# A change to a kernel

A Trainium2 kernel in Tile for eight cores. Each change is traced through the code before it is run; then its result is given, and at the end why.

## The inputs

From the reference program:

~~~python
kernel_name = 'mk_xattn_ffn_d1_seqx_r2_80f759'
_drawn_inputs = setup_float32
def setup_float32(seed: int=0):
    np.random.seed(seed)
    _w = jnp.asarray
    def _rec_inputs():
        import jax
        import jax.numpy as jnp
        _rk = jax.random.key(0)
        x = -0.000125 + 0.9999 * jax.random.normal(jax.random.fold_in(_rk, 1), (8, 100, 512), jnp.float32)
        _lenS = 100 - jax.random.randint(jax.random.fold_in(_rk, 7), (8,), 0, max(1, 100 // 4) + 1, jnp.int32)
        _lenS2 = 722 - jax.random.randint(jax.random.fold_in(_rk, 8), (8,), 0, max(1, 722 // 4) + 1, jnp.int32)
        _ctx_1024P = jax.random.normal(jax.random.fold_in(_rk, 11), (8, 16, 512), jnp.float32)
        _ctx_1024c = jax.random.dirichlet(jax.random.fold_in(_rk, 511), 0.3 * jnp.ones((16,), jnp.float32), (8, 722))
        _ctx_1024t = jnp.einsum('bsk,bkd->bsd', _ctx_1024c, _ctx_1024P)
        _ctx_1024t = _ctx_1024t * jax.lax.rsqrt(jnp.mean(jnp.square(_ctx_1024t)) + 1e-12) * 0.953939
        ctx_1024 = -1.78809e-06 + 0.0312453 * (_ctx_1024t + 0.3 * jax.random.normal(jax.random.fold_in(_rk, 611), (8, 722, 512), jnp.float32))
        return (x, ctx_1024)
    x, ctx_1024 = _rec_inputs()
    def _L0_xattn_setup():
        import jax, jax.numpy as jnp
        import numpy as np
        E, T, H, F = (16, 1024, 512, 2048)
        key = jax.random.key(0)
        kx, k1, k2, k3 = jax.random.split(key, 4)
        s = 1.0 / np.sqrt(H)
        return {'x': jax.random.normal(kx, (E, T, H), dtype=jnp.float32), 'w1': jax.random.normal(k1, (E, F, H), dtype=jnp.float32) * s, 'v1': jax.random.normal(k2, (E, F, H), dtype=jnp.float32) * s, 'w2': jax.random.normal(k3, (E, F, H), dtype=jnp.float32) * s}
    _L0_xattn_all = _L0_xattn_setup()
    _L0_xattn_in = {k: v for k, v in _L0_xattn_all.items() if k in ()}
    del _L0_xattn_all
    def _L0_ffn_setup():
        import jax, jax.numpy as jnp
        import numpy as np
        B, S, D, F, E = (2, 1024, 512, 1024, 16)
        key = jax.random.key(0)
        k = jax.random.split(key, 4)
        scale1 = float(np.sqrt(2.0 / D))
        scale2 = float(np.sqrt(2.0 / F))
        return {'h': jax.random.normal(k[0], (B, S, D), dtype=jnp.float32), 'router_w': jax.random.normal(k[1], (D, E), dtype=jnp.float32) * (1.0 / np.sqrt(D)), 'w1': jax.random.normal(k[2], (E, D, F), dtype=jnp.float32) * scale1, 'b1': jnp.zeros((E, F), dtype=jnp.float32), 'w2': jax.random.normal(k[3], (E, F, D), dtype=jnp.float32) * scale2, 'b2': jnp.zeros((E, D), dtype=jnp.float32)}
    _L0_ffn_all = _L0_ffn_setup()
    _L0_ffn_in = {k: v for k, v in _L0_ffn_all.items() if k in ('router_w', 'w1', 'b1', 'w2', 'b2')}
    del _L0_ffn_all
    return {'x': x, 'ctx_1024': ctx_1024, 'L0_ffn_router_w': _L0_ffn_in['router_w'], 'L0_ffn_w1': _L0_ffn_in['w1'], 'L0_ffn_b1': _L0_ffn_in['b1'], 'L0_ffn_w2': _L0_ffn_in['w2'], 'L0_ffn_b2': _L0_ffn_in['b2']}
def setup_float32(seed=0):
    import zlib
    import numpy as np
    out = dict(_drawn_inputs(seed))
    spreads = {'L0_ffn_b1': (0.0, 0.416), 'L0_ffn_b2': (0.0, 0.407)}
    factors = {}
    for name, (base, spread) in spreads.items():
        noise = np.random.default_rng([zlib.crc32(name.encode()), seed]).standard_normal(out[name].shape)
        drawn = base * np.exp(spread * noise) if base else spread * noise
        out[name] = jnp.asarray(drawn.astype(out[name].dtype))
    for name, factor in factors.items():
        out[name] = (out[name] * factor).astype(out[name].dtype)
    return out
def setup_inputs():
    return {k: jnp.asarray(v).astype(jnp.bfloat16) for k, v in setup_float32(0).items()}
~~~

## The kernel

This version passes the check below.

~~~python
import concourse.bass as bass
from concourse import mybir
BF = mybir.dt.bfloat16
F32 = mybir.dt.float32
U32 = mybir.dt.uint32
I32 = mybir.dt.int32
ACT = mybir.ActivationFunctionType
ALU = mybir.AluOpType
AX = mybir.AxisListType
ET = mybir.EngineType
G = [list(range(8))]
MESH = ("core_a", "core_b", "hbm")
T, D, S, E, F = 100, 512, 722, 16, 1024
NB = 8
CAP = 256
W = CAP - 2
XW = T + E + 1
def input_shard_spec():
    return {
        "x": (MESH, None, None),
        "ctx_1024": (MESH, None, None),
        "L0_ffn_w1": (MESH, None, None),
        "L0_ffn_b1": (MESH, None),
        "L0_ffn_w2": (MESH, None, None),
    }
def kernel(tc, ins, outs):
    nc = tc.nc
    x, ctx = ins["x"], ins["ctx_1024"]
    rw, w1, b1 = ins["L0_ffn_router_w"], ins["L0_ffn_w1"], ins["L0_ffn_b1"]
    w2, b2 = ins["L0_ffn_w2"], ins["L0_ffn_b2"]
    out = outs[0]
    SB = [min(128, S - 128 * j) for j in range(6)]
    PE, AC, DV = ET.PE, ET.Activation, ET.DVE
    with tc.sbuf_pool(name="sb", bufs=1) as pool, tc.psum_pool(name="ps", bufs=1) as psp, \
            tc.manual_schedule(engines={PE, AC, DV, ET.Pool}):
        def sb(shape, dt, name):
            return pool.tile(shape, dt, name=name)
        def ps(shape, dt, name, bank):
            return psp.tile(shape, dt, name=name, tag=f"b{bank}")
        x_sb = sb([T, D], BF, "x_sb")
        nc.sync.dma_start(out=x_sb[:], in_=x[0])
        xw = sb([128, 4, XW], BF, "xw")
        ctx_sb = sb([128, 6, D], BF, "ctx_sb")
        cf = ctx[0]
        nc.vector.memset(xw[:, :, T + E:], 1.0)
        nc.scalar.dma_start(out=ctx_sb[:, 0:2, :], in_=cf[0:256].rearrange("(q p) d -> p q d", p=128))
        nc.sync.dma_start(out=ctx_sb[:, 2:4, :], in_=cf[256:512].rearrange("(q p) d -> p q d", p=128))
        nc.scalar.dma_start(out=ctx_sb[:, 4, :], in_=cf[512:640])
        nc.sync.dma_start(out=ctx_sb[0:82, 5, :], in_=cf[640:722])
        nc.sync.dma_start(out=xw[:, :, T:T + E], in_=rw[:, :].rearrange("(k p) e -> p k e", p=128))
        w1_sb = sb([128, 2, 4, F], BF, "w1_sb")
        w2_sb = sb([128, 2, 8, D], BF, "w2_sb")
        b1_sb = sb([128, 2, F], BF, "b1_sb")
        b2_sb = sb([128, D], BF, "b2_sb")
        zero = sb([128, 512], BF, "zero")
        nc.vector.memset(zero[:], 0.0)
        ones = sb([128, CAP], BF, "ones")
        nc.vector.memset(ones[:], 1.0)
        ones32 = sb([T, 128], F32, "ones32")
        nc.vector.memset(ones32[:], 1.0)
        mhalf = sb([T, 1], F32, "mhalf")
        nc.vector.memset(mhalf[:], -0.5)
        qinc = sb([128, 2 * NB + 1], F32, "qinc")
        nc.vector.memset(qinc[:, 0:1], 1.0)
        qs = sb([128, NB], F32, "qs")
        nc.vector.memset(qs[:], 0.0)
        ohT = sb([128, T], BF, "ohT")
        nc.vector.memset(ohT[:], 0.0)
        nc.vector.memset(b2_sb[:], 0.0)
        ctxT = sb([128, 6, 4, 128], BF, "ctxT")
        nc.vector.memset(ctxT[:, 5, :, SB[5]:], 0.0)
        warm_in = sb([128, 1], F32, "warm_in")
        nc.vector.memset(warm_in[:], 0.0)
        dummy = sb([128, 1], F32, "dummy")
        nc.scalar.activation(out=dummy[:], in_=warm_in[:], func=ACT.Gelu_apprx_tanh)
        ident = sb([128, 128], BF, "ident")
        nc.gpsimd.affine_select(out=ident[:], in_=ones[:, :128], pattern=[[-1, 128]], compare_op=ALU.is_equal,
                                fill=0.0, base=0, channel_multiplier=1)
        tri = sb([T, T], BF, "tri")
        nc.gpsimd.affine_select(out=tri[:], in_=ones[:T, :T], pattern=[[1, T]], compare_op=ALU.is_gt,
                                fill=0.0, base=0, channel_multiplier=-1)
        iota_i = sb([128, CAP], I32, "iota_i")
        xall = [sb([128, NB, 256], BF, f"xall{i}") for i in range(2)]
        for i in range(2):
            nc.sync.dma_start(out=xall[i][96:].rearrange("p (a b) f -> p a (b f)", a=4), in_=zero[96:].unsqueeze(1).to_broadcast([32, 4, 512]))
        for e in range(2):
            for i in range(2):
                nc.sync.dma_start(out=w1_sb[:, e, :, i * 512:(i + 1) * 512],
                                  in_=w1[e, :, i * 512:(i + 1) * 512].rearrange("(k p) f -> p k f", p=128))
        iota0 = sb([T, E], F32, "iota0")
        iotab = sb([128, CAP], BF, "iotab")
        def pool_setup():
            nc.gpsimd.iota(iota_i[:], pattern=[[1, CAP]], base=0, channel_multiplier=0)
            nc.gpsimd.tensor_copy(iota0[:], iota_i[:T, :E])
            nc.gpsimd.tensor_scalar(out=iotab[:], in0=iota_i[:], scalar1=1.0, scalar2=None, op0=ALU.add)
            nc.gpsimd.memset(iotab[:, W:], -1.0)
        pool_setup()
        def ln_stats(srcs, name):
            st = sb([T, len(srcs), 6], F32, name + "_st")
            for i, src in enumerate(srcs):
                nc.vector.bn_stats(out=st[:, i], in_=src)
            mv = sb([T, 2], F32, name + "_mv")
            nc.vector.bn_aggr(out=mv[:], in_=st[:].rearrange("p a b -> p (a b)"))
            ve = sb([T, 1], F32, name + "_ve")
            nc.vector.tensor_scalar(out=ve[:], in0=mv[:, 1:2], scalar1=1e-5, scalar2=None, op0=ALU.add)
            rstd = sb([T, 1], F32, name + "_rstd")
            pw = nc.gpsimd.tensor_tensor(out=rstd[:], in0=ve[:], in1=mhalf[:], op=ALU.pow)
            nm = sb([T, 1], F32, name + "_nm")
            nc.vector.tensor_scalar(out=nm[:], in0=mv[:, 0:1], scalar1=-1.0, scalar2=None, op0=ALU.mult)
            return mv, rstd, nm, pw
        def warm(n, bank, cols=256):
            z = ps([128, cols], F32, "z", bank)
            for _ in range(n):
                nc.tensor.matmul(z[:], lhsT=zero[:, :128], rhs=zero[:, :cols], start=True, stop=True)
        warm(10, 7)
        xT_ps = ps([128, 4, T], BF, "xT_ps", 3)
        for k in range(4):
            nc.tensor.transpose(xT_ps[:, k], x_sb[:, k * 128:(k + 1) * 128], ident[:T, :T])
        nc.scalar.copy(xw[:, :, :T], xT_ps[:])
        mv1, rstd1, nm1, pw1 = ln_stats([x_sb[:]], "l1")
        with tc.issue_after(pw1.ins):
            nc.gpsimd.memset(b1_sb[:], 0.0)
        nc.sync.dma_start(out=b1_sb[0:1], in_=b1[:, :].rearrange("(o e) f -> o e f", o=1))
        dg = sb([T, 2, T], F32, "dg")
        nc.vector.tensor_scalar(out=dg[:, 0], in0=ident[:T, :T], scalar1=nm1[:], scalar2=None, op0=ALU.mult)
        mc = sb([128, 2 * T], F32, "mc")
        csn = sb([T, E], F32, "csn")
        x1_ps = [ps([128, 2, XW], F32, f"x1_ps{p}", (4, 5, 3)[p]) for p in range(2)]
        t32 = sb([128, 6, T], F32, "t32")
        g32 = sb([128, 6, T], F32, "g32")
        h = sb([128, 6, T], BF, "h")
        c32 = sb([128, 6, E + 1], F32, "c32")
        chl = sb([128, 6, 2, E + 1], BF, "chl")
        def ctx_t(j, copy):
            n = SB[j]
            tp = ps([128, 4, 128], BF, "tp", j % 3)
            for k in range(4):
                nc.tensor.transpose(tp[:, k, :n], ctx_sb[:n, j, k * 128:(k + 1) * 128], ident[:n, :n])
            copy(ctxT[:, j, :, :n], tp[:, :, :n])
        def mm1(j):
            for k in range(4):
                nc.tensor.matmul(x1_ps[j // 2][:, j % 2], lhsT=ctxT[:, j, k], rhs=xw[:, k], start=(k == 0), stop=(k == 3))
        def act1(p, eng):
            xp, s = x1_ps[p], slice(2 * p, 2 * p + 2)
            for i in range(2):
                nc.vector.scalar_tensor_tensor(out=t32[:, 2 * p + i], in0=mc[:, :T], scalar=xp[:, i, T + E:], in1=xp[:, i, :T],
                                               op0=ALU.mult, op1=ALU.add)
            mrb = mc[:, T:2 * T].unsqueeze(1).to_broadcast([128, 2, T])
            nc.vector.tensor_tensor(out=t32[:, s], in0=t32[:, s], in1=mrb, op=ALU.mult)
            nc.scalar.copy(c32[:, s], xp[:, :, T:])
            nc.scalar.copy(chl[:, s, 0], xp[:, :, T:])
            nc.scalar.activation(out=g32[:, s], in_=t32[:, s], func=ACT.Gelu_apprx_tanh)
            nc.gpsimd.tensor_tensor(out=chl[:, s, 1], in0=c32[:, s], in1=chl[:, s, 0], op=ALU.subtract)
            eng.tensor_tensor(out=h[:, s], in0=t32[:, s], in1=g32[:, s], op=ALU.mult)
        def mm2(p):
            for i in range(2):
                j, n = 2 * p + i, SB[2 * p + i]
                for l in range(2):
                    nc.tensor.matmul(lg_ps, lhsT=h[:n, j], rhs=chl[:n, j, l], start=False, stop=(j == 5 and l == 1))
                for a in range(2):
                    nc.tensor.matmul(x2_ps[a], lhsT=h[:n, j], rhs=ctx_sb[:n, j, a * 256:(a + 1) * 256], start=False, stop=(j == 5))
        vcopy, scopy = nc.vector.tensor_copy, nc.scalar.copy
        nc.vector.tensor_scalar(out=dg[:, 1], in0=ident[:T, :T], scalar1=rstd1[:], scalar2=None, op0=ALU.mult)
        ctx_t(0, scopy)
        ctx_t(1, vcopy)
        ctx_t(2, scopy)
        mc_ps = ps([128, 2 * T], F32, "mc_ps", 3)
        nc.tensor.matmul(mc_ps[:], lhsT=ones32[:], rhs=dg[:], start=True, stop=True)
        nc.vector.tensor_copy(mc[:], mc_ps[:])
        mm1(0)
        mm1(1)
        ctx_t(3, scopy)
        ctx_t(4, scopy)
        mm1(2)
        ctx_t(5, scopy)
        act1(0, nc.gpsimd)
        mm1(3)
        act1(1, nc.gpsimd)
        cs_ps = ps([T, E], F32, "cs_ps", 6)
        for k in range(4):
            nc.tensor.matmul(cs_ps[:], lhsT=ones[:, :T], rhs=xw[:, k, T:T + E], start=(k == 0), stop=(k == 3))
        x2a_ps = ps([T, 256], F32, "x2a_ps", 0)
        x2b_ps = ps([T, 256], F32, "x2b_ps", 7)
        x2_ps = (x2a_ps[:], x2b_ps[:])
        for a in range(2):
            nc.tensor.matmul(x2_ps[a], lhsT=ident[:T, :T], rhs=x_sb[:, a * 256:(a + 1) * 256], start=True, stop=False)
        x1_ps.append(ps([128, 2, XW], F32, "x1_ps2", 3))
        mm1(4)
        mm1(5)
        lg_ps = ps([T, E + 1], F32, "lg_ps", 4)[:]
        for k in range(4):
            nc.tensor.matmul(lg_ps, lhsT=xw[:, k, :T], rhs=xw[:, k, T:], start=(k == 0), stop=False)
        act1(2, nc.vector)
        nc.scalar.activation(out=dummy[:], in_=warm_in[:], func=ACT.Gelu)
        nc.vector.tensor_scalar(out=csn[:], in0=cs_ps[:], scalar1=-1.0 / D, scalar2=None, op0=ALU.mult)
        mm2(0)
        mm2(1)
        mm2(2)
        oall = sb([T, 2, NB], BF, "oall")
        with tc.collective(replica_groups=G, shared_outs=[oall[:], xall[0][:T], xall[1][:T]], sems=3, stream="o") as cc:
            nm2 = sb([T, 1], F32, "nm2")
            nc.vector.tensor_scalar(out=nm2[:], in0=lg_ps[:, E:], scalar1=-1.0 / D, scalar2=None, op0=ALU.mult)
            lg = sb([T, E], F32, "lg")
            nc.vector.scalar_tensor_tensor(out=lg[:], in0=csn[:], scalar=lg_ps[:, E:], in1=lg_ps[:, :E], op0=ALU.mult, op1=ALU.add)
            sq = sb([T, 256], BF, "sq")
            ss = sb([T, 2], F32, "ss")
            for a in range(2):
                nc.scalar.activation(out=sq[:], in_=x2_ps[a], func=ACT.Square, bias=nm2[:], accum_out=ss[:, a:a + 1])
            mx = sb([T, 8], F32, "mx")
            nc.vector.max(mx[:], lg[:])
            mi = sb([T, 8], U32, "mi")
            nc.vector.max_index(mi[:], mx[:], lg[:])
            mif = sb([T, 1], F32, "mif")
            nc.vector.tensor_copy(mif[:], mi[:, 0:1])
            oh = sb([T, E], BF, "oh")
            nc.vector.tensor_scalar(out=oh[:], in0=iota0[:], scalar1=mif[:], scalar2=None, op0=ALU.is_equal)
            var2 = sb([T, 1], F32, "var2")
            nc.vector.tensor_tensor(out=var2[:], in0=ss[:, 0:1], in1=ss[:, 1:2], op=ALU.add)
            nc.vector.tensor_scalar(out=var2[:], in0=var2[:], scalar1=1.0 / D, scalar2=1e-5, op0=ALU.mult, op1=ALU.add)
            incs = [cc.remote_dma_broadcast_einops(oall[:], oh[:].rearrange("p (s e) -> p s e", s=8), remote_sem=cc.sems[0],
                                                   rearrange="R p S e -> S p e R")]
            rstd2 = sb([T, 1], F32, "rstd2")
            nc.gpsimd.tensor_tensor(out=rstd2[:], in0=var2[:], in1=mhalf[:], op=ALU.pow)
            shift = sb([T, 1], F32, "shift")
            nc.vector.tensor_tensor(out=shift[:], in0=nm2[:], in1=rstd2[:], op=ALU.mult)
            xn2 = [sb([T, 256], BF, f"xn2{i}") for i in range(2)]
            nc.scalar.activation(out=xn2[0][:], in_=x2_ps[0], func=ACT.Identity, scale=rstd2[:], bias=shift[:])
            nc.vector.tensor_scalar(out=xn2[1][:], in0=x2_ps[1], scalar1=nm2[:], scalar2=rstd2[:],
                                    op0=ALU.add, op1=ALU.mult)
            for i in range(2):
                incs.append(cc.remote_dma_broadcast_einops(xall[i][:T], xn2[i][:], remote_sem=cc.sems[1 + i],
                                                           repeat="R p f -> S p R f"))
            for s, inc, dst in zip(cc.sems, incs, (oall[:], xall[0][:T], xall[1][:T])):
                cc.wait_inc(s, inc, acquire=[dst])
            sent = cc.last_trigger
        for i in range(2):
            for e in range(2):
                dma = nc.sync.dma_start(out=w2_sb[:, e, i * 4:(i + 1) * 4],
                                        in_=w2[e, i * 512:(i + 1) * 512].rearrange("(k p) f -> p k f", p=128))
                tc.add_manual_dep(dma.ins, sent.ins.name,
                                  mybir.DependencyInfo(mybir.DependencyClass.Sync, mybir.DependencyReason.DATA),
                                  reason="the tokens leave first")
        nc.sync.dma_start(out=b2_sb[0:E, :], in_=b2[:, :])
        pieces = ((0, 1), (2,), (3,))
        part = [sb([128, NB, len(p), T], BF, f"part{i}") for i, p in enumerate(pieces)]
        yr = [sb([128, NB, len(p), T], BF, f"yr{i}") for i, p in enumerate(pieces)]
        fall = [sb([T, NB, 256], BF, f"fall{i}") for i in range(2)]
        fin = [sb([T, 256], BF, f"fin{i}") for i in range(2)]
        with tc.collective(replica_groups=G, shared_outs=[t[:] for t in yr + fall], sems=5, stream="r") as cc:
            z = sb([T, 1], F32, "z")
            nc.vector.tensor_scalar(out=z[:], in0=mx[:, 0:1], scalar1=rstd2[:], scalar2=0.5, op0=ALU.mult, op1=ALU.mult)
            th = sb([T, 1], F32, "th")
            nc.scalar.activation(out=th[:], in_=z[:], func=ACT.Tanh)
            x2 = sb([T, D], F32, "x2")
            for a in range(2):
                nc.scalar.copy(x2[:, a * 256:(a + 1) * 256], x2_ps[a])
            gate = sb([T, 1], F32, "gate")
            nc.vector.tensor_scalar(out=gate[:], in0=th[:], scalar1=0.5, scalar2=0.5, op0=ALU.mult, op1=ALU.add)
            warm(9, 6, 512)
            oflat = oall[:].rearrange("p e b -> p (e b)")
            pc_ps = ps([128, 2, 2 * NB], F32, "pc_ps", 7)
            nc.tensor.matmul(pc_ps[:, 1], lhsT=ones[:T, :128], rhs=oflat, start=True, stop=True)
            nc.tensor.matmul(pc_ps[:T, 0], lhsT=tri[:], rhs=oflat, start=True, stop=True)
            ohT_ps = ps([E, T], BF, "ohT_ps", 6)
            nc.tensor.transpose(ohT_ps[:], oh[:], ident[:T, :T])
            nc.scalar.copy(ohT[:E], ohT_ps[:])
            bb_ps = ps([T, D], F32, "bb_ps", 5)
            nc.tensor.matmul(bb_ps[:], lhsT=ohT[:], rhs=b2_sb[:], start=True, stop=True)
            nc.vector.tensor_tensor_scan(out=qinc[:, 1:], data0=ones[:, :2 * NB], data1=pc_ps[:, 1], initial=1.0,
                                         op0=ALU.mult, op1=ALU.add)
            cn = sb([1, 3], F32, "cn")
            nc.gpsimd.tensor_scalar(out=cn[:, 0:2], in0=qinc[0:1, NB::NB], scalar1=-1.0, scalar2=float(W), op0=ALU.add, op1=ALU.min)
            nc.gpsimd.tensor_tensor(out=cn[:, 2:3], in0=cn[:, 1:2], in1=cn[:, 0:1], op=ALU.subtract)
            ci = sb([1, 4], I32, "ci")
            nc.gpsimd.tensor_scalar(out=ci[:, 0:3], in0=cn[:], scalar1=1.0, scalar2=None, op0=ALU.max)
            nc.gpsimd.tensor_copy(ci[:, 3:4], cn[:, 0:1])
            q = sb([T, 2 * NB], F32, "q")
            nc.vector.tensor_tensor(out=q[:], in0=pc_ps[:T, 0], in1=qinc[:T, :2 * NB], op=ALU.add)
            nc.vector.tensor_tensor(out=q[:], in0=q[:], in1=oflat, op=ALU.mult)
            nc.vector.tensor_tensor(out=qs[:T], in0=q[:, :NB], in1=q[:, NB:], op=ALU.add)
            P = sb([128, NB, CAP], BF, "P")
            for b in range(NB):
                nc.vector.tensor_scalar(out=P[:, b], in0=iotab[:], scalar1=qs[:, b:b + 1], scalar2=None, op0=ALU.is_equal)
            def widths(engine, et, *cols):
                return [nc.values_load(ci[0:1, c:c + 1], engines=[et], min_val=0, max_val=CAP,
                                       skip_runtime_bounds_check_because="clamped to the slots in use") for c in cols]
            aA, aB = widths(nc.scalar, AC, 0, 2)
            asr = [nc.scalar.shape_register(i) for i in range(4)]
            nc.scalar.move_shape(asr, [[(1, aA), (CAP, 2)], [(1, aA)], [(1, aB), (CAP, 2)], [(1, aA), (2 * CAP, 2)]])
            (off,) = widths(nc.vector, DV, 3)
            res = sb([T, D], F32, "res")
            nc.vector.scalar_tensor_tensor(out=res[:], in0=bb_ps[:], scalar=gate[:], in1=x2[:], op0=ALU.mult, op1=ALU.add)
            PT = sb([128, 2, NB, T], BF, "PT")
            def slots_to_tokens(m):
                pt = ps([128, NB, T], BF, "pt", m)
                for b in range(NB):
                    nc.tensor.transpose(pt[:, b], P[:T, b, m * 128:(m + 1) * 128], ident[:T, :T])
                nc.vector.tensor_copy(PT[:, m], pt[:])
            xs = [sb([128, 4, CAP], BF, f"xs{e}") for e in range(2)]
            gps = [ps([128, 2 * CAP], F32, f"gp{k}", (2, 3, 4, 7)[k]) for k in range(4)]
            for k in range(4):
                nc.tensor.matmul(gps[k][:], lhsT=zero[:, :128], rhs=zero[:], start=True, stop=True)
            nA, nAB, nB = widths(nc.tensor, PE, 0, 1, 2)
            sr = [nc.tensor.shape_register(i) for i in range(3)]
            nc.tensor.move_shape(sr, [[(1, nA)], [(1, nB)], [(1, nAB)]])
            for k in range(4):
                gp = gps[k]
                gd = gp[:, :CAP].shape_from_register(sr[2])
                for b in range(NB):
                    nc.tensor.matmul(gd, lhsT=xall[k // 2][:, b, (k % 2) * 128:(k % 2 + 1) * 128],
                                     rhs=P[:, b].shape_from_register(sr[2]), start=(b == 0), stop=(b == NB - 1))
                nc.scalar.activation(out=xs[0][:, k].shape_from_register(asr[1]), in_=gp[:, :CAP].shape_from_register(asr[1]), func=ACT.Copy)
                nc.vector.tensor_copy(xs[1][:, k], gp[:, bass.ds(off, CAP)])
            slots_to_tokens(0)
            slots_to_tokens(1)
            hT = [sb([128, 8, CAP], BF, f"hT{e}") for e in range(2)]
            for e in range(2):
                for c2 in range(4):
                    hp = ps([128, 2, CAP], F32, "hp", (5, 6, 0, 1)[c2])
                    for i in range(2):
                        c = 2 * c2 + i
                        hd = hp[:, i].shape_from_register(sr[e])
                        nc.tensor.matmul(hd, lhsT=b1_sb[:, e, c * 128:(c + 1) * 128],
                                         rhs=ones[:].shape_from_register(sr[e]), start=True, stop=False)
                        for k in range(4):
                            nc.tensor.matmul(hd, lhsT=w1_sb[:, e, k, c * 128:(c + 1) * 128],
                                             rhs=xs[e][:, k].shape_from_register(sr[e]), start=False, stop=(k == 3))
                    nc.scalar.activation(out=hT[e][:, 2 * c2:2 * c2 + 2].shape_from_register(asr[2 * e]),
                                         in_=hp[:].shape_from_register(asr[2 * e]), func=ACT.Gelu)
            ysb = sb([128, 2, 4, 128], BF, "ysb")
            yT = sb([128, 4, 2 * CAP], BF, "yT")
            def stage2(c):
                ya = ps([128, CAP], F32, "ya", (5, 6)[c % 2])
                yb = gps[c]
                for e, y in enumerate((ya, yb)):
                    yd = y[:, :CAP].shape_from_register(sr[e])
                    for k in range(8):
                        nc.tensor.matmul(yd, lhsT=w2_sb[:, e, k, c * 128:(c + 1) * 128],
                                         rhs=hT[e][:, k].shape_from_register(sr[e]), start=(k == 0), stop=(k == 7))
                nc.scalar.activation(out=yT[:, c, :CAP].shape_from_register(asr[1]), in_=ya[:].shape_from_register(asr[1]), func=ACT.Copy)
                nc.vector.tensor_copy(yT[:, c, bass.ds(off, CAP)], yb[:, :CAP])
            def y_rows(c):
                tp = ps([128, 2, 128], BF, "typ", c % 2)
                for m in range(2):
                    nc.tensor.transpose(tp[:, m], yT[:, c, m * 128:(m + 1) * 128], ident[:])
                scopy(ysb[:, :, c], tp[:])
            def ungather(c):
                i, j = (0, c) if c < 2 else (c - 1, 0)
                for g in range(2):
                    up = ps([128, 4, T], F32, "up", ((2, 3), (4, 5), (6, 2), (3, 4))[c][g])
                    for m in range(2):
                        nc.tensor.matmul(up[:], lhsT=ysb[:, m, c], rhs=PT[:, m, 4 * g:4 * g + 4], start=(m == 0), stop=(m == 1))
                    (vcopy if g else scopy)(part[i][:, 4 * g:4 * g + 4, j], up[:])
            stage2(0)
            stage2(1)
            y_rows(0)
            stage2(2)
            y_rows(1)
            ungather(0)
            stage2(3)
            y_rows(2)
            ungather(1)
            y_rows(3)
            ungather(2)
            ungather(3)
            for i in range(3):
                inc = cc.remote_dma_broadcast_einops(yr[i][:].rearrange("p r c t -> p r (c t)"),
                                                     part[i][:].rearrange("p s c t -> p s (c t)"),
                                                     remote_sem=cc.sems[i], rearrange="R p S f -> S p R f")
                cc.wait_inc(cc.sems[i], inc, acquire=[yr[i][:]])
            for i, p in enumerate(pieces):
                sm = ps([T, len(p), 128], F32, "sm", (7, 0, 1)[i])
                for j in range(len(p)):
                    for b in range(NB):
                        nc.tensor.matmul(sm[:, j], lhsT=yr[i][:, b, j], rhs=ident[:], start=(b == 0), stop=(b == NB - 1))
                lo, hi, H = p[0] * 128, (p[-1] + 1) * 128, p[0] // 2
                nc.vector.scalar_tensor_tensor(out=fin[H][:, lo - 256 * H:hi - 256 * H], in0=sm[:].rearrange("t c d -> t (c d)"),
                                               scalar=gate[:], in1=res[:, lo:hi], op0=ALU.mult, op1=ALU.add)
                if i != 1:
                    inc = cc.remote_dma_broadcast_einops(fall[H][:], fin[H][:], remote_sem=cc.sems[3 + H], repeat="R p f -> S p R f")
                    cc.wait_inc(cc.sems[3 + H], inc, acquire=[fall[H][:]])
                    nc.sync.dma_start(out=out[:, :, H * 256:(H + 1) * 256].rearrange("b t d -> t b d"), in_=fall[H][:])
~~~

## The check

Each version is built for the chip and then run in the instruction-level simulator with its race detector on. The run must end, and the outputs must be finite and agree with the reference within bounds. A version can fail by a data race, a semaphore race, a deadlock, NaN or inf, wrong values, a read of memory that it has not written, or a refusal by the build. The simulator fills memory that was never written with NaN and refuses most reads of bytes that still belong to an earlier tile. Tile gives a tile its slot at its first write; tiles of one tag take their slots in the order in which the code first writes them, while other ready work may be reordered; a deadlock over slots is found when the kernel is built.

## Change 1, to the kernel above

~~~diff
--- before.py
+++ after.py
@@ -1,5 +1,6 @@
 import concourse.bass as bass
 from concourse import mybir
+from concourse.replica_groups import get_cc_xor_peer_info
 BF = mybir.dt.bfloat16
 F32 = mybir.dt.float32
 U32 = mybir.dt.uint32
@@ -46,8 +47,9 @@
         nc.scalar.dma_start(out=ctx_sb[:, 0:2, :], in_=cf[0:256].rearrange("(q p) d -> p q d", p=128))
         nc.sync.dma_start(out=ctx_sb[:, 2:4, :], in_=cf[256:512].rearrange("(q p) d -> p q d", p=128))
         nc.scalar.dma_start(out=ctx_sb[:, 4, :], in_=cf[512:640])
+        rw_sb = sb([128, 4, E], BF, "rw_sb")
+        nc.sync.dma_start(out=rw_sb[:], in_=rw[:, :].rearrange("(k p) e -> p k e", p=128))
         nc.sync.dma_start(out=ctx_sb[0:82, 5, :], in_=cf[640:722])
-        nc.sync.dma_start(out=xw[:, :, T:T + E], in_=rw[:, :].rearrange("(k p) e -> p k e", p=128))
         w1_sb = sb([128, 2, 4, F], BF, "w1_sb")
         w2_sb = sb([128, 2, 8, D], BF, "w2_sb")
         b1_sb = sb([128, 2, F], BF, "b1_sb")
@@ -164,6 +166,7 @@
         ctx_t(0, scopy)
         ctx_t(1, vcopy)
         ctx_t(2, scopy)
+        nc.vector.tensor_copy(xw[:, :, T:T + E], rw_sb[:])
         mc_ps = ps([128, 2 * T], F32, "mc_ps", 3)
         nc.tensor.matmul(mc_ps[:], lhsT=ones32[:], rhs=dg[:], start=True, stop=True)
         nc.vector.tensor_copy(mc[:], mc_ps[:])
@@ -279,7 +282,11 @@
             nc.vector.tensor_tensor(out=q[:], in0=q[:], in1=oflat, op=ALU.mult)
             nc.vector.tensor_tensor(out=qs[:T], in0=q[:, :NB], in1=q[:, NB:], op=ALU.add)
             P = sb([128, NB, CAP], BF, "P")
-            for b in range(NB):
+            for b in range(2):
+                dist = sb([128, CAP], BF, f"dist{b}")
+                nc.scalar.activation(out=dist[:], in_=iotab[:], func=ACT.Abs, scale=-1.0, bias=qs[:, b:b + 1])
+                nc.scalar.activation(out=P[:, b], in_=dist[:], func=ACT.Relu, scale=-1.0, bias=1.0)
+            for b in range(2, NB):
                 nc.vector.tensor_scalar(out=P[:, b], in0=iotab[:], scalar1=qs[:, b:b + 1], scalar2=None, op0=ALU.is_equal)
             def widths(engine, et, *cols):
                 return [nc.values_load(ci[0:1, c:c + 1], engines=[et], min_val=0, max_val=CAP,
@@ -357,12 +364,24 @@
             stage2(2)
             y_rows(1)
             ungather(0)
+            ungather(1)
             stage2(3)
             y_rows(2)
-            ungather(1)
             y_rows(3)
             ungather(2)
             ungather(3)
+            def to_rank0(H):
+                sem = cc.sems[3 + H]
+                scopy(fall[H][:, 0], fin[H][:])
+                for arm in tc.SwitchCoreId([ET.Pool], n=128):
+                    r = arm.logical % 8
+                    peers = [get_cc_xor_peer_info(arm.logical - r + q, q, node_id_4=arm.node_id_4) for q in range(8)]
+                    if r == 0:
+                        cc.wait_inc(sem, sum(bin(p.peer_dma_mask).count("1") for p in peers[1:]), acquire=[fall[H][:]])
+                    else:
+                        p = peers[r]
+                        cc.remote_dma(fall[H][:, r], fin[H][:], remote_sem=sem, pid=p.peer_pid,
+                                      routing_id=p.peer_routing_id, dma_engine_mask=p.peer_dma_mask)
             for i in range(3):
                 inc = cc.remote_dma_broadcast_einops(yr[i][:].rearrange("p r c t -> p r (c t)"),
                                                      part[i][:].rearrange("p s c t -> p s (c t)"),
@@ -377,6 +396,5 @@
                 nc.vector.scalar_tensor_tensor(out=fin[H][:, lo - 256 * H:hi - 256 * H], in0=sm[:].rearrange("t c d -> t (c d)"),
                                                scalar=gate[:], in1=res[:, lo:hi], op0=ALU.mult, op1=ALU.add)
                 if i != 1:
-                    inc = cc.remote_dma_broadcast_einops(fall[H][:], fin[H][:], remote_sem=cc.sems[3 + H], repeat="R p f -> S p R f")
-                    cc.wait_inc(cc.sems[3 + H], inc, acquire=[fall[H][:]])
+                    to_rank0(H)
                     nc.sync.dma_start(out=out[:, :, H * 256:(H + 1) * 256].rearrange("b t d -> t b d"), in_=fall[H][:])
~~~

### Trace

1. The diff, hunk by hunk.
 - An import of `get_cc_xor_peer_info`.
 - The router weights now land in the new tile `rw_sb` [128,4,16] bf16; the DMA straight into `xw[:, :, T:T + E]` is gone.
 - After `ctx_t(2)`, a VectorE copy moves `rw_sb` into `xw[:, :, 100:116]`.
 - `P[:, 0]` and `P[:, 1]` are made on ScalarE through `dist0` and `dist1`; blocks 2 to 7 stay on VectorE.
 - `ungather(1)` (banks 4 and 5) moves ahead of `stage2(3)` (banks 6 and 7).
 - `to_rank0` replaces the broadcast of `fin[H]` into `fall[H]` and its wait, on `cc.sems[3]` and `cc.sems[4]`.

2. Router weights: who writes `xw` columns 100 to 115 before the first read? The first reader of those columns is `mm1(0)`, whose `rhs=xw[:, k]` covers all 117 columns. The copy is traced before `mm1(0)`, and `cs_ps` and `lg_ps` read later still. Source and destination are both [128,4,16]. Column 116 keeps its memset and columns 0 to 99 their ScalarE copy, so the three writers are disjoint. Tile orders DMA, copy and matmul through the tiles. On VectorE the copy follows `ctx_t(1)`'s evacuation and waits only for a DMA that depends on nothing in the kernel. This one closes.

3. Does the ScalarE form of `P` equal the comparison? `iotab` holds 1 to 254, then -1 twice. `qs` holds integers: 0 for unselected tokens and for rows 100 to 127 (memset), otherwise 1 or more. `dist = |qs - iotab|`, then `relu(1 - dist)`.
 - `qs`=1, iota=1: dist 0, result 1.
 - `qs`=7, iota=8: dist 1, result 0.
 - `qs`=0, iota=-1: dist 1, result 0; the old comparison also gave 0.
 - `qs`=800, iota=3: dist 797 rounds in bf16 but stays far above 1, result 0.
 Every nonzero integer distance is at least 1 after rounding, so the values agree.

4. Are those instructions legal and free of a cycle? ScalarE reads SBUF bf16 and a [128,1] fp32 bias, and the other bias is the constant 1.0. The Trainium skill's page "ScalarE: Activation LUTs" gives `func(scale * in + bias)` with immediate or per-partition operands, and lists relu and abs as filler in every table set. The `Abs` waits for `qs`, made by VectorE from `pc_ps` and `oflat`. Nothing in that chain waits for a later ScalarE instruction: `ohT` is copied earlier on the ScalarE queue, so `bb_ps` for `res` is not held by it. `dist0` and `dist1` have separate names, hence separate slots. Growth is 128 + 2 × 512 bytes per partition, which is small.

5. Does the moved `ungather(1)` break a bank rotation? `up` for c=1 takes banks 4 and 5. Bank 4 last held `gps[2]`, read in `stage2(2)`; bank 5 last held `ya` of `stage2(2)`. Both evacuations are traced before `ungather(1)`. `stage2(3)` then takes bank 6 (previously `ya` of `stage2(1)`) and accumulates in `gps[3]`, bank 7. `ungather(2)` takes bank 6 after `stage2(3)`, and bank 2 after `ungather(0)`. `ungather(3)` takes banks 3 and 4, after `ungather(0)` and `ungather(1)`. Per tag, first writes follow code order. `ysb[:, :, 1]` comes from `y_rows(1)`, which stands earlier. No slot cycle appears.

6. `to_rank0`, rank 0. `scopy(fall[H][:, 0], fin[H][:])` fills slot 0. The Pool arm for r=0 waits for the sum of the mask popcounts of peers 1 to 7, then acquires `fall[H]`. For q=3 the call asks for core base+3 xor 3, which is base; rank 3 sends with `peers[3]`, the same entry, so each sender's mask is counted once. The local write touches slot 0 and the remote ones slots 1 to 7, so they are disjoint. How many increments `remote_dma` posts per mask bit is in no printed line; the sum is at least consistent with one per engine. Rank 0's output DMA then reads eight filled slots.

7. `to_rank0`, rank 1, H=0. `scopy` fills slot 0 with rank 1's own tokens. The arm for r=1 runs `cc.remote_dma(fall[H][:, r], fin[H][:], ...)`, whose destination is on rank 0, not this core. Nobody sends to rank 1: every sender uses its entry towards base. So which write fills `fall[0][:, 1:8]` on rank 1? `fall` has its own name in a `bufs=1` pool, receives no memset, and the only other writer, the broadcast to all ranks, was removed together with its wait. Seven of the eight slots, 7 × 256 × 2 = 3584 bytes on each of 100 partitions, stay unwritten.

8. Are those slots read there? The line `nc.sync.dma_start(out=out[:, :, H * 256:(H + 1) * 256]..., in_=fall[H][:])` lies outside every arm, so rank 1 executes it over all eight slots. It copies seven unwritten token blocks to its `out`. The same holds for ranks 2 to 7, and again for H=1. Rank 7, the last, fills slot 0 with its own tokens, although slot 7 would be its place. Even the one written slot there is in the wrong block.

9. Does something hide this? The printed lines declare no sharding of the output, and the passing kernel gave every rank the whole result. Which ranks' outputs are compared is not printed. If only rank 0's is taken and unwritten source bytes of a DMA pass unnoticed, the values would be right. The read itself nevertheless happens on every schedule on seven ranks, from memory that the simulator fills with NaN.

10. Weighing. The router copy, the ScalarE masks and the bank order hold. The certain fault is the output DMA on ranks 1 to 7, reading `fall[H][:, 1:]` that nothing has written on those cores; the NaN it carries into `out` is the consequence. The forecast is a failure by a read of unwritten memory, with some chance of a pass if only rank 0 counts.

Verdict before the run: it reads memory that it has not written, or goes out of bounds (chance of passing: 40 in 100).

### Result

The version read memory that it had not written, or went out of bounds.

~~~text
concourse.bass_interp.WorkerFailure: Worker process crashed during simulation: 4 (exit code 1), 5 (exit code 1), 6 (exit code 1), 7 (exit code 1), 8 (exit code 1)
Worker 4 raised RuntimeError: Attempt to read data for sbuf tensor fall0_375 (id: 64) accessed memory that's partially uninitialized
(The other workers' errors are in this exception's `raised`, and on stderr.)
~~~

## Why change 1 failed

Another version passed the same check. Against the failing version:

~~~diff
--- before.py
+++ after.py
@@ -373,11 +373,12 @@
             def to_rank0(H):
                 sem = cc.sems[3 + H]
                 scopy(fall[H][:, 0], fin[H][:])
-                for arm in tc.SwitchCoreId([ET.Pool], n=128):
+                for arm in tc.SwitchCoreId([ET.Pool, ET.SP], n=128):
                     r = arm.logical % 8
                     peers = [get_cc_xor_peer_info(arm.logical - r + q, q, node_id_4=arm.node_id_4) for q in range(8)]
                     if r == 0:
                         cc.wait_inc(sem, sum(bin(p.peer_dma_mask).count("1") for p in peers[1:]), acquire=[fall[H][:]])
+                        nc.sync.dma_start(out=out[:, :, H * 256:(H + 1) * 256].rearrange("b t d -> t b d"), in_=fall[H][:])
                     else:
                         p = peers[r]
                         cc.remote_dma(fall[H][:, r], fin[H][:], remote_sem=sem, pid=p.peer_pid,
@@ -397,4 +398,3 @@
                                                scalar=gate[:], in1=res[:, lo:hi], op0=ALU.mult, op1=ALU.add)
                 if i != 1:
                     to_rank0(H)
-                    nc.sync.dma_start(out=out[:, :, H * 256:(H + 1) * 256].rearrange("b t d -> t b d"), in_=fall[H][:])
~~~

On ranks 1 to 7 only `scopy(fall[H][:, 0], fin[H][:])` writes `fall[H]`. Their arm, `cc.remote_dma(fall[H][:, r], fin[H][:], ...)`, pushes to rank 0, and the broadcast that used to fill all eight slots was removed. Yet `nc.sync.dma_start(out=out[:, :, H * 256:(H + 1) * 256]...` stands after the join, so every rank runs it over `fall[H][:]`. The count announced in the r == 0 arm gives those ranks no data: a reader after the join waits for the largest announced count, and the join pads the other arms up to it.

So seven of eight slots, 7 × 256 × 2 = 3584 bytes on each of 100 partitions, are unwritten when read; the message itself says of `fall0_375` only "partially uninitialized". The deciding rule is the checker's refusal of unwritten bytes; the code shows they are unwritten.

The repair moves the DMA into the r == 0 arm, adds `ET.SP` to the switch and deletes the line after the join. Ranks 1 to 7 no longer read `fall[H]` there: a cure of the read. On a chip the old line would copy stale bytes into those ranks' `out`; whether anyone uses that output no printed line or skill page settles, and it was not run.

The trace in hindsight. The forecast was right. Steps 7 and 8 decided it: seven slots without a writer, and an output DMA outside every arm. Step 6 is false in "The Pool arm for r=0 waits": `cc.wait_inc` executes nothing by default; it declares the count, and the later reader of `fall[H]` waits. Step 8 is false in "It copies seven unwritten token blocks to its `out`", and step 10 in "the NaN it carries into `out` is the consequence": the simulator refused the read itself. Step 9's doubt is settled: the unwritten source bytes of the DMA do not pass unnoticed. The passing version leaves ranks 1 to 7 without a write of `out` and still passes, so the check does not need theirs. Step 6's increments per mask bit are in no printed line; the pass supports the sum in the simulator.

To carry over. When a broadcast to all ranks becomes a send to one rank, check every later reader of the receive buffer on the other ranks: a read left outside the core switch still runs there, over slots that nothing fills any more.
